# Graph attention stack ending in a hyperbolic neighbour aggregation

A Trainium2 kernel in raw Bass, and a series of changes to it. Each change is traced through the code, then its result is given.

The kernel runs graph layers over 2048 nodes with 64 features, with each engine following its own instruction stream and named semaphores ordering every exchange. The tensor engine writes products and transposes into eight PSUM banks, and the vector and scalar engines read them out, while GpSimd does elementwise work in SBUF. The final phase centres on a tile loop over `TILES3`. For each tile the tensor engine puts denominators in bank 0 and distances in bank 1, the vector engine clamps them, the scalar engine takes logarithms and exponentials, GpSimd subtracts, and the weights return to the tensor engine for sums in banks 4 to 7. The work buffers `wA` to `wD` have `NW` = 8 slots, and a slot is reused only after `sums` shows that the tile eight steps earlier is finished.

## The inputs

The reference program's inputs, by name, type and shape:

~~~text
x: float32 [2048, 64]
adj: int32 [2048, 2048]
L0_gnn_Qw: float32 [64, 512]
L0_gnn_Qb: float32 [512]
L0_gnn_Kw: float32 [64, 512]
L0_gnn_Kb: float32 [512]
L0_gnn_Vw: float32 [64, 512]
L0_gnn_Vb: float32 [512]
L0_gnn_a: float32 [8, 1024, 8]
L0_gnn_Pw: float32 [512, 64]
L0_gnn_Pb: float32 [64]
L1_gnn_w_k: float32 [64, 8]
L1_gnn_w_q: float32 [64, 8]
L2_gnn_W: float32 [64, 64]
L2_gnn_a: float32 [128, 1]
~~~

## The kernel

This version passes the check below. Parts that the changes do not touch are left out, as marked.

~~~python
import math
from contextlib import ExitStack
import concourse.bass as bass
from concourse import mybir
P = 128
ALU = mybir.AluOpType
ACT = mybir.ActivationFunctionType
AX = mybir.AxisListType
F32 = mybir.dt.float32
BF16 = mybir.dt.bfloat16
U8 = mybir.dt.uint8
I32 = mybir.dt.int32
LN_EPS = 1e-5
NORM_EPS = 1e-12
BALL_EPS = 1e-7
SLOPE = 0.2
HUGE = 3e38
ROW_CAP = 60.0
COL_CAP = 25.0
def gnn_stack(nc, x_d, adj_d, Qw, Qb, Kw, Kb, Vw, Vb, a_rel, Pw, Pb, w_k, w_q, W2, a2, out_d):
    N, D = x_d.shape
    NT = N // P
    H = a_rel.shape[2]
    DM = Qw.shape[1]
    DC = DM // P
    REL = 2
    E = w_k.shape[1]
    HALF = 512
    TW = 2 * HALF
    NB = N // TW
    PARTS = 3
    DA = D + 1
    DX = D + 2
    RING = 16
    BLOCKS = N // HALF
    PER_HEAD = BLOCKS * NT
    SLOTS = 6
    TRIO = 3
    MAIN, DEN = 6, 7
    BLKS = 4
    NINE = PARTS * PARTS
    STAGED = 16
    NQ = 2 * REL * H
    ctx = ExitStack()
    with ctx:
        def sb(name, shape, dt=F32):
            return ctx.enter_context(nc.sbuf_tensor(name, shape, dt))
# ... lines 48 to 69 left out
        at = [0]
        def part(n, shape=None):
            v = big[:, at[0]:at[0] + n]
            at[0] += n
            return v
# ... lines 75 to 89 left out
        DR = HALF // 32
# ... lines 91 to 108 left out
        NADJ = RING * HALF * 2 // N
        eT = big[:, :].rearrange("p (t n) -> p t n", t=NT)
        Q_PART, K_PART = (0, 1, 0, 2, 0, 1), (0, 0, 1, 0, 2, 1)
        ER = len(Q_PART) * E
# ... lines 113 to 115 left out
        KQ = NT * 2 * E
# ... lines 117 to 123 left out
        Y = [y[:, :, :], h[:, :, 0:D], y[:, :, :], h[:, :, 0:D]]
        APPS = len(Y)
        TB = HALF // P
# ... lines 127 to 130 left out
        NW = 8
# ... lines 132 to 141 left out
        ps = ctx.enter_context(nc.psum_tensor("ps", [P, 8, HALF], F32))
        psb = ps[:, :, :].rearrange("p b n -> p (b n)").bitcast(BF16).rearrange("p (b n) -> p b n", b=8)
        split_d = nc.dram_tensor("split_scratch", [NQ, PARTS, N], BF16, kind="Internal").ap()
        m_d = nc.dram_tensor("max_scratch", [H, N], F32, kind="Internal").ap()
        m2_d = nc.dram_tensor("max2_scratch", [1, N], F32, kind="Internal").ap()
        den_d = nc.dram_tensor("den_scratch", [H * BLOCKS, 4, HALF], F32, kind="Internal").ap()
        rden_d = nc.dram_tensor("rden_scratch", [H * BLOCKS, HALF], F32, kind="Internal").ap()
        names = """x_in w_in a_in l12_in staged0 staged1 vrow_in0 vrow_in1 vrow2 rows_out out_done ids ids2
            ones dve_chain adj_turned adj_copied adj_copied_b ln_var ln_std h_ready h_turned hT_ready
            w_turned w_copied wa_done wall_ready s_done mx_done mx_read mxrow mxb tab_in tab_ready split_ready
            split_turned split_copied m_turned m_copied m_out vw_done vw_ready vp_done vp_read v_scaled
            based crossed relus floored selected products denned main_free den_free den_dma den_in rden_ready rden_dma rrow_in0 rrow_in1 normed added
            last_den last_rows acc_rows out_turned fold_ready x_ready kq_done kq_ready kqn_done big_ready kq_t big_b big_s
            big_bias e_scores e_exp e_masked e_products y_read y_turned y_ready y_products wh_done
            wh_ready s2_done gated products2 denned2 half2_out acc2_out den2_out den2_turned
            x2 den dis den_c dis_c logs ratio ratioc un l1 l2 art scl scl_e wgt wm3 turned3
            mirrored sums z_turned th_in th h3_ready h2_ready beta_ready s2_scaled v_ready h_dot coef_ready
            h_scaled g_turned g_read g_read_b""".split()
        s = {n: ctx.enter_context(nc.semaphore(n)) for n in names}
        adj_in = [ctx.enter_context(nc.semaphore(f"adj_in{n}")) for n in range(NADJ)]
        staged = [s["staged0"], s["staged1"]]
        vrow_in = [s["vrow_in0"], s["vrow_in1"]]
        rrow_in = [s["rrow_in0"], s["rrow_in1"]]
        def bc(v, n=D):
            return v.unsqueeze(2).to_broadcast([P, NT, n])
        TILES0 = H * PER_HEAD
        BY_ROW = H * BLOCKS - 2
        VISITS = -(-TILES0 // TRIO)
        UNITS = TILES0 // 4 * 3
        def units(v):
            return min(max(9 * (v - 3) // 4, 0), UNITS)
        def trio(v):
            return range(TRIO * v, min(TRIO * v + TRIO, TILES0)) if 0 <= v < VISITS else ()
        LAST = next(v for v in range(2 * VISITS) if units(v) == UNITS)
        block = ctx.enter_context(nc.Block())
        @block.sync
        def _(sp):
# ... lines 179 to 185 left out
            sp.dma_start(pw[:, :, :], Pw.rearrange("(c p) n -> p c n", p=P)).then_inc(s["a_in"], 16)
            sp.dma_start(pb[:, :], Pb.rearrange("(o n) -> o n", o=1).to_broadcast([P, D])).then_inc(s["l12_in"], 16)
            sp.dma_start(wkq[:, 0:E], w_k).then_inc(s["l12_in"], 16)
            sp.dma_start(wkq[:, E:2 * E], w_q).then_inc(s["l12_in"], 16)
            sp.dma_start(w2[:, :], W2).then_inc(s["l12_in"], 16)
            with nc.allow_non_contiguous_dma(reason="128 values"):
                sp.dma_start(a12[:, :], a2.rearrange("(c p) o -> p (c o)", c=2)).then_inc(s["l12_in"], 16)
            sp.wait_ge(s["m_copied"], 1)
            sp.dma_start(m_d.rearrange("h (t n) -> (h t) n", n=P), mT[:, :]).then_inc(s["m_out"], 16)
# ... lines 195 to 199 left out
            def stage_row(head):
                sp.dma_start(vrow[:, head % 2, :], m_d[head:head + 1, :].to_broadcast([P, N])).then_inc(vrow_in[head % 2], 16)
            def stage_rows(head, q):
                b, g, w = head % 2, q // 2, q % 2
                r0 = 32 * g + NINE * w
                sp.dma_start(op_l[r0:r0 + NINE, b, :],
                             split_d[(2 + w) * H + head, :, :].unsqueeze(1).to_broadcast([PARTS, PARTS, N]))\
                    .then_inc(staged[b], 16)
                sp.dma_start(op_r[r0:r0 + NINE, b, :],
                             split_d[w * H + head, :, :].unsqueeze(0).to_broadcast([PARTS, PARTS, N]))\
                    .then_inc(staged[b], 16)
            def stage_slot(n, c):
                head, q = (n + BLOCKS + 1) // BLOCKS, (n + 1) % BLOCKS * 3 + c
                if 2 <= head < H:
                    if q == 0:
                        stage_row(head)
                    elif q < 9:
                        stage_rows(head, q - 1)
# ... lines 218 to 245 left out
        PROLOGUE = [("hT", 0), ("fold", 0), ("adj", 0), ("s", 0), ("adj", 1), ("value", 0), ("max", 0), ("adj", 2),
# ... lines 247 to 253 left out
        MIRROR = [c > jt // (HALF // P) for jt, c in TILES3]
        MIRRORS = [sum(MIRROR[:k + 1]) for k in range(n3)]
        LAG_T, LAG_M, LAG_S = 4, 5, 6
        LAG_E = 3
        LAG_W, LAG_P = 5, 7
        @block.gpsimd
        def _(pool):
            pool.memset(ident[:, :], 0.0).then_inc(s["ids"], 1)
            pool.memset(identb[:, :], 0.0).then_inc(s["ids"], 1)
            pool.wait_ge(s["ids"], 2)
            for m in (ident, identb):
                pool.affine_select(out=m[:, :], in_=m[:, :], compare_op=ALU.not_equal, fill=1.0, base=0,
                                   pattern=[[-1, P]], channel_multiplier=1).then_inc(s["ids2"], 1)
            for t in range(NADJ):
                pool.dma_start(adjb[:, t, :], adj_d[t * P:(t + 1) * P, :]).then_inc(adj_in[t], 16)
            pool.memset(onesf[:, :], 1.0).then_inc(s["ones"], 1)
            for t in range(NADJ, NT):
                pool.wait_ge(s["adj_turned"], 2 * (t - NADJ + 1))
                pool.dma_start(adjb[:, t % NADJ, :], adj_d[t * P:(t + 1) * P, :])\
                    .then_inc(adj_in[t % NADJ], 16)
            def scale_values(head):
                pool.tensor_tensor(vp[:, head, :, :], vp[:, head, :, :], q0[:, head, :].unsqueeze(2).to_broadcast([P, NT, D]),
                                   ALU.mult).then_inc(s["v_scaled"], 1)
            def normalise(n):
                i0 = n % BLOCKS * HALF
                pool.wait_ge(s["main_free"], n + 1)
                pool.wait_ge(rrow_in[n % 2], 16 * (n // 2 + 1))
                dst = accT[:, i0:i0 + HALF] if n < BLOCKS else blk[:, n % BLKS, :]
                pool.tensor_tensor(dst, blk[:, n % BLKS, :], rrow[:, n % 2, :], ALU.mult).then_inc(s["normed"], 1)
            pool.wait_ge(s["vp_read"], NT)
            pool.wait_ge(s["tab_ready"], 1)
            scale_values(0)
            pool.wait_ge(s["adj_turned"], 2 * NT)
            for k in range(TILES0):
                head, jt, i0 = k // PER_HEAD, k % NT, k // NT % BLOCKS * HALF
                if k % PER_HEAD == 0:
                    pool.wait_ge(vrow_in[head % 2], 16 * (head // 2 + 1))
                if k >= RING and k % 4 == 0:
                    pool.wait_ge(s["denned"], (k - RING) // 4 + 1)
                pool.tensor_scalar(ring[:, k % RING, :], vrow[:, head % 2, i0:i0 + HALF], HUGE,
                                   g0[:, head, jt:jt + 1], ALU.min, ALU.max).then_inc(s["based"], 1)
                if k % PER_HEAD == 8 and head + 1 < H:
                    scale_values(head + 1)
                if k % NT == 14 and 0 <= k // NT - 2 < BY_ROW:
                    normalise(k // NT - 2)
            for k in range(n3 + 1):
                if k < n3:
                    u = k % NW
                    pool.wait_ge(s["logs"], 2 * k + 2)
                    pool.tensor_tensor(wB[:, u, :], wB[:, u, :], wA[:, u, :], ALU.subtract).then_inc(s["ratio"], 1)
                if k >= 1:
                    u = (k - 1) % NW
                    pool.wait_ge(s["l2"], k)
                    pool.tensor_tensor(wD[:, u, :], wD[:, u, :], wC[:, u, :], ALU.subtract).then_inc(s["art"], 1)
            hf = h[:, :, 0:D]
            pool.wait_ge(s["beta_ready"], 1)
            pool.tensor_tensor(y[:, :, :], z[:, :, 0:D], bc(stat[:, 0, :]), ALU.mult).then_inc(s["s2_scaled"], 1)
            pool.wait_ge(s["v_ready"], 1)
            pool.tensor_tensor(work[:, :, :], hf, y[:, :, :], ALU.mult).then_inc(s["h_dot"], 1)
            pool.wait_ge(s["coef_ready"], 1)
            pool.tensor_tensor(work[:, :, :], hf, bc(stat[:, 4, :]), ALU.mult).then_inc(s["h_scaled"], 1)
        @block.vector
        def _(dve):
            chain = [0]
            def link(ins):
                chain[0] += 1
                ins.then_inc(s["dve_chain"], 1)
                dve.wait_ge(s["dve_chain"], chain[0])
            def ts(out, in_, s1, s2, o0, o1=None):
                if o1 is None:
                    return dve.tensor_scalar(out, in_, s1, None, o0)
                return dve.tensor_scalar(out, in_, s1, s2, o0, o1)
            def tt(out, a, b, op):
                return dve.tensor_tensor(out, a, b, op)
            roots = [0]
            def root(dst, var):
                ts(stat[:, 4, :], var, 1.0, None, ALU.mult).then_inc(s["ln_var"], 1)
                roots[0] += 1
                dve.wait_ge(s["ln_std"], roots[0])
                link(dve.reciprocal(stat[:, 6, :], stat[:, 5, :]))
                link(tt(stat[:, 6, :], stat[:, 6, :], var, ALU.mult))
                link(tt(stat[:, 6, :], stat[:, 6, :], stat[:, 5, :], ALU.add))
                link(ts(stat[:, 6, :], stat[:, 6, :], 0.5, None, ALU.mult))
                link(dve.reciprocal(dst, stat[:, 6, :]))
            def center(v):
                link(dve.reduce_sum(stat[:, 0, :], v, AX.X))
                link(dve.scalar_tensor_tensor(work[:, :, :], bc(stat[:, 0, :]), -1.0 / D, v, ALU.mult, ALU.add))
            def sum_squares(dst, v, scratch):
                link(tt(scratch, v, v, ALU.mult))
                link(dve.reduce_sum(dst, scratch, AX.X))
            def layer_norm(signal=None):
                center(x[:, :, :])
                sum_squares(stat[:, 1, :], work[:, :, :], h[:, :, 0:D])
                link(ts(stat[:, 1, :], stat[:, 1, :], 1.0 / D, LN_EPS, ALU.mult, ALU.add))
                root(stat[:, 2, :], stat[:, 1, :])
                r = dve.scalar_tensor_tensor(h[:, :, 0:D], work[:, :, :], 0.0, bc(stat[:, 2, :]), ALU.max, ALU.mult)
                if signal:
                    r.then_inc(s[signal], 1)
                else:
                    link(r)
            def split3(src, rem, dst):
                link(dve.tensor_copy(dst[:, :, 0, :], src))
                link(tt(rem, src, dst[:, :, 0, :], ALU.subtract))
                link(dve.tensor_copy(dst[:, :, 1, :], rem))
                link(tt(rem, rem, dst[:, :, 1, :], ALU.subtract))
                dve.tensor_copy(dst[:, :, 2, :], rem).then_inc(s["split_ready"], 1)
            def copy_h(n, rows):
                dve.wait_ge(s["h_turned"], n)
                dve.tensor_copy(hT[0:rows, 0:N // 2], ps[0:rows, 0:2, :].rearrange("p b n -> p (b n)"))\
                    .then_inc(s["hT_ready"], 1)
            dve.memset(h[:, :, D:DA], 1.0)
            dve.wait_ge(s["x_in"], 16)
            layer_norm("h_ready")
            dve.wait_ge(s["w_turned"], 1)
            for n in range(3):
                r = dve.tensor_copy(wT[:, n, :, :], ps[:, 4 + n, 0:DC * P].rearrange("p (c n) -> p c n", c=DC)[:, :, 0:DA])
# ... lines 370 to 380 left out
            RH = REL * H
            dve.reduce_max(small[:, 0:RH], s_nat[:, RH:2 * RH, :], AX.X).then_inc(s["mx_done"], 1)
            dve.wait_ge(s["mx_read"], 1)
            link(dve.reduce_max(small[0:RH, 20:21], ps[0:RH, 7, 0:P], AX.X))
            ts(small[0:RH, 24:24 + RH], ident[0:RH, 0:RH], small[0:RH, 20:21], None, ALU.mult).then_inc(s["mxrow"], 1)
            dve.wait_ge(s["mxb"], 1)
            link(dve.tensor_copy(small[:, 40:40 + RH], ps[:, 7, P:P + RH]))
# ... lines 388 to 398 left out
            link(tt(m_nat[:, 0:H, :], m_nat[:, H:RH, :], m_nat[:, 0:H, :], ALU.subtract))
            ts(etab[:, 3 * RH:3 * RH + H, :], m_nat[:, 0:H, :], ROW_CAP, None, ALU.min).then_inc(s["tab_in"], 1)
            dve.wait_ge(s["tab_ready"], 1)
            grow, col = etab[:, 3 * RH:3 * RH + H, :], etab[:, 2 * RH + H:3 * RH, :]
# ... lines 403 to 412 left out
            HB = NT // 2
# ... lines 414 to 417 left out
            def select(k):
                jt, i0 = k % NT, k // NT % BLOCKS * HALF
                dve.wait_ge(s["based"], k + 1)
                dve.wait_ge(s["floored"], k + 1)
                dve.copy_predicated(ring[:, k % RING, :], mask[:, jt, i0:i0 + HALF], ps[:, k % SLOTS, :])\
                    .then_inc(s["selected"], 1)
            def reciprocal_row(n):
                b = n % 2
                dve.wait_ge(s["den_in"], 16 * (n + 1))
                link(dve.reduce_sum(rden0[:, 2 + b, :], den4[:, b, :, :].rearrange("p w n -> p n w"), AX.X))
                dve.reciprocal(rden0[:, b, :], rden0[:, 2 + b, :]).then_inc(s["rden_ready"], 1)
            def add_block(n):
                i0 = n % BLOCKS * HALF
                dve.wait_ge(s["normed"], n + 1)
                if n >= 2 * BLOCKS:
                    dve.wait_ge(s["added"], n - 2 * BLOCKS + 1)
                dve.tensor_tensor(accT[:, i0:i0 + HALF], accT[:, i0:i0 + HALF], blk[:, n % BLKS, :], ALU.add)\
                    .then_inc(s["added"], 1)
            dve.wait_ge(s["ids2"], 2)
            link(tt(fold2[:, 0:D], ident[:, 0:D], ident[:, D:2 * D], ALU.add))
            dve.reduce_sum(fold2[:, D:D + 1], ident[:, 0:P:32], AX.X).then_inc(s["fold_ready"], 1)
            for k in range(TILES0):
                select(k)
# ... lines 441 to 444 left out
                if k == TILES0 // 2:
                    dve.wait_ge(s["l12_in"], 16 * 5)
                    link(tt(x[:, :, :], x[:, :, :], pb[:, :].unsqueeze(1).to_broadcast([P, NT, D]), ALU.add))
            dve.wait_ge(s["last_den"], 1)
# ... lines 449 to 484 left out
            dve.wait_ge(s["big_s"], 1)
            ts(small[:, 6:7], ps[:, 5, 2 * P:2 * P + 1], -1.0, None, ALU.mult).then_inc(s["big_bias"], 1)
            for k in range(n1):
                jt, b = TILES1[k]
                e = eT[:, jt, b * TW:(b + 1) * TW]
                dve.wait_ge(s["e_exp"], k + 1)
                tt(e, e, mask[:, jt, b * TW:(b + 1) * TW], ALU.mult).then_inc(s["e_masked"], 1)
            def take_y(n, c):
                dve.wait_ge(s["y_turned"], n * BLOCKS + c + 1)
# ... lines 494 to 507 left out
            for n in range(APPS):
# ... lines 509 to 511 left out
                if weight is not None:
                    dve.wait_ge(s["y_ready"], (n + 1) * BLOCKS)
                    link(dve.scalar_tensor_tensor(x[:, :, :], Y[n], weight, x[:, :, :], ALU.mult, ALU.add))
            dve.wait_ge(s["w_turned"], 2)
            dve.tensor_copy(w2T[:, :], ps[0:D, 4, 0:D]).then_inc(s["w_copied"], 1)
            dve.wait_ge(s["wa_done"], 2)
# ... lines 518 to 530 left out
            ts(tab2[:, 1, :], s2v[:, 1, :], 1.0 - SLOPE, None, ALU.mult)
            ts(tab2[:, 2, :], s2v[:, 1, :], SLOPE, None, ALU.mult).then_inc(s["tab_in"], 1)
            dve.wait_ge(s["m_turned"], 2)
            dve.tensor_copy(mT[0:NT, :], ps[0:NT, 4, 0:P]).then_inc(s["m_copied"], 1)
# ... lines 535 to 553 left out
            link(tt(y[:, :, :], ps[:, 0:2, :].rearrange("p b (t d) -> p (b t) d", d=D), bc(stat[:, 3, :]), ALU.mult))
            ts(work[:, :, :], y[:, :, :], 0.0, None, ALU.min).then_inc(s["x2"], 1)
            link(dve.scalar_tensor_tensor(x[:, :, :], y[:, :, :], 0.0, x[:, :, :], ALU.max, ALU.add))
            dve.wait_ge(s["x2"], 2)
            link(dve.scalar_tensor_tensor(x[:, :, :], work[:, :, :], 1.0, x[:, :, :], ALU.subtract, ALU.add))
            layer_norm("h3_ready")
            dve.wait_ge(s["h3_ready"], 1)
            link(tt(work[:, :, :], h[:, :, 0:D], h[:, :, 0:D], ALU.mult))
            link(dve.reduce_sum(h[:, :, DA:DX].rearrange("p t o -> p (t o)"), work[:, :, :], AX.X))
            for v in range(2):
                dve.memset(g3[:, v, :, D + v:D + v + 1], 1.0)
                r = dve.tensor_copy(g3[:, v, :, D + 1 - v:D + 2 - v], h[:, :, DA:DX])
            r.then_inc(s["h_ready"], 1)
            for dst, bank, sem, n in ((lhs3, 0, s["h_turned"], 4), (rden, 4, s["g_turned"], 1), (rdis, 0, s["g_turned"], 2)):
                dve.wait_ge(sem, n)
                dve.tensor_copy(dst[0:DX, 0:TW], ps[0:DX, bank:bank + 2, :].rearrange("p b n -> p (b n)"))\
                    .then_inc(s["g_read"], 1)
            top = 1.0 - 1e-5
            for k in range(n3 + LAG_M):
                if k >= LAG_M and MIRROR[k - LAG_M]:
                    m = k - LAG_M
                    u, (jt, c) = m % NW, TILES3[m]
                    j0 = c * (HALF // P)
                    dve.wait_ge(s["turned3"], MIRRORS[m])
                    tt(wA[:, u, :].rearrange("p (j n) -> p j n", n=P),
                       ps[:, 2, :].rearrange("p (j n) -> p j n", n=P),
                       mask[:, j0:j0 + HALF // P, jt * P:(jt + 1) * P], ALU.mult).then_inc(s["mirrored"], 1)
                if k < n3:
                    u = k % NW
                    if k >= NW:
                        dve.wait_ge(s["sums"], k - NW + 1)
                    dve.wait_ge(s["den"], k + 1)
                    ts(wA[:, u, :], ps[:, 0, :], BALL_EPS, top, ALU.max, ALU.mult).then_inc(s["den_c"], 1)
                    dve.wait_ge(s["dis"], k + 1)
                    ts(wB[:, u, :], ps[:, 1, :], BALL_EPS, 1.0 / top, ALU.max, ALU.mult)\
                        .then_inc(s["dis_c"], 1)
                if 2 <= k < n3 + 2:
                    u = (k - 2) % NW
                    dve.wait_ge(s["un"], k - 1)
                    dve.scalar_tensor_tensor(wB[:, u, :], wB[:, u, :], 0.5, wA[:, u, :], ALU.mult, ALU.subtract)\
                        .then_inc(s["scl"], 1)
                if 3 <= k < n3 + 3:
                    m = k - 3
                    u, (jt, c) = m % NW, TILES3[m]
                    dve.wait_ge(s["scl_e"], m + 1)
                    dve.wait_ge(s["art"], m + 1)
                    tt(wD[:, u, :], ps[:, 3, :], wD[:, u, :], ALU.mult).then_inc(s["wgt"], 1)
                    dve.wait_ge(s["wgt"], m + 1)
                    tt(wC[:, u, :], wD[:, u, :], mask[:, jt, c * HALF:(c + 1) * HALF], ALU.mult).then_inc(s["wm3"], 1)
            dve.wait_ge(s["sums"], n3)
            dve.tensor_copy(yT[0:DX, 0:TW], ps[0:DX, 4:6, :].rearrange("p b n -> p (b n)")).then_inc(s["y_read"], 1)
            dve.wait_ge(s["z_turned"], 1)
            link(dve.tensor_copy(z[:, :, :], ps[:, 0:4, :].rearrange("p b (t d) -> p (b t) d", d=P)[:, :, 0:DX]))
            hf, n2 = h[:, :, 0:D], h[:, :, DA:DX].rearrange("p t o -> p (t o)")
            S2, S1, S3 = z[:, :, 0:D], z[:, :, D], z[:, :, DA]
            def dot(dst, a, b):
                link(tt(w3[:, :, :], a, b, ALU.mult))
                link(dve.reduce_sum(dst, w3[:, :, :], AX.X))
            beta, c2 = stat[:, 0, :], stat[:, 1, :]
            yy = small[:, 40:40 + NT]
            ts(beta, n2, -1.0, 1.0, ALU.mult, ALU.add).then_inc(s["beta_ready"], 1)
            dve.wait_ge(s["beta_ready"], 1)
            link(ts(c2, beta, BALL_EPS, None, ALU.max))
            dot(stat[:, 2, :], hf, S2)
            link(dve.scalar_tensor_tensor(stat[:, 2, :], stat[:, 2, :], -2.0, S1, ALU.mult, ALU.add))
            link(tt(stat[:, 2, :], stat[:, 2, :], S3, ALU.add))
            link(tt(work[:, :, :], hf, bc(stat[:, 2, :]), ALU.mult))
            dve.wait_ge(s["s2_scaled"], 1)
            link(tt(y[:, :, :], y[:, :, :], work[:, :, :], ALU.subtract))
            ts(y[:, :, :], y[:, :, :], 0.5, None, ALU.mult).then_inc(s["v_ready"], 1)
            dve.wait_ge(s["v_ready"], 1)
            dot(yy, y[:, :, :], y[:, :, :])
            link(ts(stat[:, 3, :], yy, 1e-30, None, ALU.max))
            root(stat[:, 7, :], stat[:, 3, :])
            link(tt(stat[:, 6, :], stat[:, 6, :], c2, ALU.mult))
            link(ts(stat[:, 6, :], stat[:, 6, :], BALL_EPS, None, ALU.max))
            link(dve.reciprocal(stat[:, 7, :], stat[:, 6, :]))
            link(tt(stat[:, 7, :], stat[:, 7, :], c2, ALU.mult))
            dve.reciprocal(stat[:, 3, :], stat[:, 7, :]).then_inc(s["th_in"], 1)
            dve.wait_ge(s["h_dot"], 1)
            link(dve.reduce_sum(stat[:, 2, :], work[:, :, :], AX.X))
            dve.wait_ge(s["th"], 1)
            link(tt(stat[:, 5, :], stat[:, 5, :], stat[:, 7, :], ALU.mult))
            link(tt(stat[:, 2, :], stat[:, 2, :], stat[:, 5, :], ALU.mult))
# ... lines 638 to 644 left out
            link(dve.reciprocal(stat[:, 2, :], stat[:, 2, :]))
            tt(stat[:, 4, :], stat[:, 4, :], stat[:, 2, :], ALU.mult).then_inc(s["coef_ready"], 1)
            link(tt(stat[:, 2, :], beta, stat[:, 2, :], ALU.mult))
            link(tt(stat[:, 2, :], stat[:, 2, :], stat[:, 5, :], ALU.mult))
            link(tt(y[:, :, :], y[:, :, :], bc(stat[:, 2, :]), ALU.mult))
            link(tt(x[:, :, :], x[:, :, :], y[:, :, :], ALU.add))
            dve.wait_ge(s["h_scaled"], 1)
            tt(x[:, :, :], x[:, :, :], work[:, :, :], ALU.add).then_inc(s["x_ready"], 4)
        @block.scalar
        def _(act):
            def root(n):
                act.wait_ge(s["ln_var"], n)
                act.activation(stat[:, 5, :], stat[:, 4, :], ACT.Sqrt).then_inc(s["ln_std"], 1)
            def copy_h(n, rows):
                act.wait_ge(s["h_turned"], n)
                act.activation(hT[0:rows, N // 2:N], ps[0:rows, 2:4, :].rearrange("p b n -> p (b n)"), ACT.Copy)\
                    .then_inc(s["hT_ready"], 1)
            HB = NT // 2
            def adj_out(t, w):
                act.wait_ge(s["adj_turned"], 2 * t + w + 1)
                act.activation(mask[:, w * HB:(w + 1) * HB, t * P:(t + 1) * P],
                               psb[:, 2 * (t % 2) + w, :].rearrange("p (j n) -> p j n", n=P),
                               ACT.Copy).then_inc(s["adj_copied_b"], 1)
            def value_out(t):
                act.wait_ge(s["vp_done"], t + 1)
                act.activation(vp[:, :, t, :], ps[:, 5 + t % 2, :].rearrange("p (h d) -> p h d", h=H), ACT.Copy)\
                    .then_inc(s["vp_read"], 1)
            root(1)
            for kind, t in PROLOGUE:
# ... lines 674 to 681 left out
                elif kind == "tab":
                    act.wait_ge(s["tab_in"], 1)
                    act.activation(etab[:, :, :], etab[:, :, :], ACT.Exp).then_inc(s["tab_ready"], 1)
            def main_out(n):
                act.wait_ge(s["products"], (n + 1) * NT // 2)
                if n >= BLKS:
                    m = n - BLKS
                    if m < BLOCKS:
                        act.wait_ge(s["normed"], m + 1)
                    else:
                        act.wait_ge(s["added"], m - BLOCKS + 1)
                act.activation(blk[:, n % BLKS, :], ps[:, MAIN, :], ACT.Copy).then_inc(s["main_free"], 1)
            def den_out(n):
                act.wait_ge(s["denned"], (n + 1) * NT // 4)
                if n >= 2:
                    act.wait_ge(s["den_dma"], 16 * (n - 1))
                act.activation(den_t[:, n % 2, :], ps[:, DEN, :], ACT.Copy).then_inc(s["den_free"], 1)
            for v in range(LAST):
                for k in trio(v):
                    act.wait_ge(s["crossed"], k + 1)
                    act.activation(ps[:, k % SLOTS, :], ps[:, k % SLOTS, :], ACT.Relu, scale=-1.0).then_inc(s["relus"], 1)
                for u in range(units(v), units(v + 1)):
                    if u % 12 == 10:
# ... lines 705 to 713 left out
            act.wait_ge(s["big_b"], 1)
            act.activation(small[0:1, 5:6], small[0:1, 4:5], ACT.Sqrt, scale=1.0 / E).then_inc(s["big_b"], 1)
            act.preload_act_table_set("natural_log_exp_and_others")
            act.wait_ge(s["big_bias"], 1)
            for k in range(n1):
                (jt, b), p2 = TILES1[k], k % 2
                act.wait_ge(s["e_scores"], k + 1)
                act.activation(eT[:, jt, b * TW:(b + 1) * TW], ps[:, 2 * p2:2 * p2 + 2, :].rearrange("p b n -> p (b n)"),
                               ACT.Exp, bias=small[:, 6:7], scale=1.0 / math.sqrt(E)).then_inc(s["e_exp"], 1)
            for n in range(APPS):
                for c in range(BLOCKS):
# ... lines 725 to 733 left out
            act.wait_ge(s["tab_in"], 2)
            act.activation(tab2[:, :, :], tab2[:, :, :], ACT.Exp).then_inc(s["tab_ready"], 1)
            for c in range(BLOCKS):
                act.wait_ge(s["products2"], (NT // 2 - 1) * BLOCKS + c + 1)
                act.activation(half2[0:D, c, :], ps[D:2 * D, c, :], ACT.Copy).then_inc(s["half2_out"], 1)
            for c in range(BLOCKS):
                act.wait_ge(s["denned2"], (NT // 4 - 1) * BLOCKS + c + 1)
                act.activation(hT[:, c * HALF:(c + 1) * HALF], ps[:, 4 + c, :], ACT.Copy).then_inc(s["den2_out"], 1)
            act.wait_ge(s["x2"], 1)
            act.activation(work[:, :, :], work[:, :, :], ACT.Exp).then_inc(s["x2"], 1)
            root(5)
            act.preload_act_table_set("natural_log_exp_and_others")
            act.wait_ge(s["h3_ready"], 1)
            for v in range(2):
                act.activation(g3[:, v, :, 0:D], h[:, :, 0:D], ACT.Copy, scale=-2.0).then_inc(s["h2_ready"], 1)
            for dst, bank, sem, n in ((lhs3, 2, s["h_turned"], 4), (rden, 6, s["g_turned"], 1), (rdis, 2, s["g_turned"], 2)):
                act.wait_ge(sem, n)
                act.activation(dst[0:DX, TW:N], ps[0:DX, bank:bank + 2, :].rearrange("p b n -> p (b n)"), ACT.Copy)\
                    .then_inc(s["g_read_b"], 1)
            for k in range(n3 + 2):
                if k < n3:
                    u = k % NW
                    act.wait_ge(s["den_c"], k + 1)
                    act.activation(wA[:, u, :], wA[:, u, :], ACT.Ln).then_inc(s["logs"], 1)
                    act.wait_ge(s["dis_c"], k + 1)
                    act.activation(wB[:, u, :], wB[:, u, :], ACT.Ln).then_inc(s["logs"], 1)
                if 1 <= k <= n3:
                    u = (k - 1) % NW
                    act.wait_ge(s["ratio"], k)
                    act.activation(wB[:, u, :], wB[:, u, :], ACT.Relu, scale=-1.0).then_inc(s["ratioc"], 1)
                    act.wait_ge(s["ratioc"], k)
                    act.activation(wC[:, u, :], wB[:, u, :], ACT.Exp, scale=-0.5).then_inc(s["un"], 1)
                    act.wait_ge(s["un"], k)
                    act.activation(wD[:, u, :], wC[:, u, :], ACT.Ln, bias=1.0, scale=1.0 - 1e-5).then_inc(s["l1"], 1)
                    act.wait_ge(s["l1"], k)
                    act.activation(wC[:, u, :], wC[:, u, :], ACT.Ln, bias=1.0, scale=-(1.0 - 1e-5)).then_inc(s["l2"], 1)
                if k >= 2:
                    u = (k - 2) % NW
                    act.wait_ge(s["scl"], k - 1)
                    if k >= 3:
                        act.wait_ge(s["wgt"], k - 2)
                    act.activation(ps[:, 3, :], wB[:, u, :], ACT.Exp).then_inc(s["scl_e"], 1)
            act.wait_ge(s["sums"], n3)
            act.activation(yT[0:DX, TW:N], ps[0:DX, 6:8, :].rearrange("p b n -> p (b n)"), ACT.Copy).then_inc(s["y_read"], 1)
            root(6)
            act.wait_ge(s["th_in"], 1)
            act.activation(stat[:, 5, :], stat[:, 3, :], ACT.Tanh).then_inc(s["th"], 1)
        @block.tensor
        def _(pe):
            def turn(dst_bank, src, rows, sem, n=NT):
                for t in range(n):
                    r = pe.transpose(ps[0:rows, dst_bank + t // 4, t % 4 * P:(t % 4 + 1) * P], src(t), ident[:, :])
                r.then_inc(sem, 1)
            pe.wait_ge(s["ids2"], 2)
            pe.wait_ge(s["w_in"], 16 * 6)
            for n in range(3):
                for c in range(DC):
                    r = pe.transpose(ps[:, 4 + n, c * P:c * P + DA], wload[:, n, c * P:(c + 1) * P], ident[0:DA, 0:DA])
            r.then_inc(s["w_turned"], 1)
            RH = REL * H
            HB = NT // 2
            nblk = NQ * PARTS * NT // P
            def adj_in_rows(t):
# ... lines 797 to 800 left out
                else:
                    pe.wait_ge(s["adj_copied_b"], min(2 * (before + 1), HB + before + 1))
                    if before >= HB:
                        pe.wait_ge(s["adj_copied"], before + 1 - HB)
# ... lines 805 to 810 left out
            def features():
                pe.wait_ge(s["h_ready"], 1)
                turn(0, lambda t: h[:, t, 0:DA], DA, s["h_turned"])
# ... lines 814 to 828 left out
            def score_vectors():
                pe.wait_ge(s["hT_ready"], 2)
                pe.wait_ge(s["wall_ready"], 1)
                for t in range(NT):
                    m = pe.matmul(ps[:, 4, t * NQ:(t + 1) * NQ], hT[0:DA, t * P:(t + 1) * P], wall[:, :],
                                  start=True, stop=True)
                m.then_inc(s["s_done"], 1)
            def value_rows(t):
                pe.wait_ge(s["vw_ready"], 1)
                if t >= 2:
                    pe.wait_ge(s["vp_read"], t - 1)
                pe.matmul(ps[:, 5 + t % 2, :], hT[0:DA, t * P:(t + 1) * P], wload[:, 2, :], start=True, stop=True)\
                    .then_inc(s["vp_done"], 1)
            def maxima(step):
                if step == 0:
                    pe.wait_ge(s["mx_done"], 1)
                    pe.transpose(ps[0:RH, 7, 0:P], small[:, 0:RH], ident[:, :]).then_inc(s["mx_read"], 1)
                elif step == 1:
                    pe.wait_ge(s["mxrow"], 1)
# ... lines 848 to 875 left out
            def cross(k):
                g = 32 * (k % 4)
                head, jt, i0 = k // PER_HEAD, k % NT, k // NT % BLOCKS * HALF
                if k % PER_HEAD == 0:
                    pe.wait_ge(staged[head % 2], 16 * STAGED * (head // 2 + 1))
                if k >= SLOTS:
                    pe.wait_ge(s["selected"], k - SLOTS + 1)
                pe.matmul(ps[:, k % SLOTS, :], op_l[g:g + 2 * NINE, head % 2, jt * P:(jt + 1) * P],
                          op_r[g:g + 2 * NINE, head % 2, i0:i0 + HALF], start=True, stop=True).then_inc(s["crossed"], 1)
            def raise_floor(k):
                g = 32 * (k % 4)
                head, jt, i0 = k // PER_HEAD, k % NT, k // NT % BLOCKS * HALF
                pe.wait_ge(s["relus"], k + 1)
                pe.matmul(ps[:, k % SLOTS, :], op_l[g:g + NINE, head % 2, jt * P:(jt + 1) * P],
                          op_r[g:g + NINE, head % 2, i0:i0 + HALF], start=False, stop=True,
                          skip_group_check=True).then_inc(s["floored"], 1)
# ... lines 892 to 902 left out
            def denominators(u):
                head, n, jt = u // PER_HEAD, u // NT, u % NT
                if jt == 0 and n >= 1:
                    pe.wait_ge(s["den_free"], n)
                for w in range(4):
                    m = pe.matmul(ps[32 * w:32 * (w + 1), DEN, :], q0[:, head, jt + w:jt + w + 1].to_broadcast([P, 32]),
                                  ring[:, (u + w) % RING, :], start=(jt == 0), stop=(jt == NT - 4))
                m.then_inc(s["denned"], 1)
# ... lines 911 to 917 left out
                for k in trio(v):
                    cross(k)
                for u in range(units(v), units(v + 1)):
                    if u % 3 < 2:
                        aggregate(4 * (u // 3) + 2 * (u % 3))
                    else:
                        denominators(4 * (u // 3))
            pe.wait_ge(s["selected"], TILES0)
            pe.wait_ge(s["fold_ready"], 1)
            pe.wait_ge(s["added"], BY_ROW - BLOCKS)
            for t in range(NT):
                m = pe.matmul(ps[:, t // 8, t % 8 * D:(t % 8 + 1) * D], accT[:, t * P:(t + 1) * P], fold2[:, 0:D],
                              start=True, stop=True)
            m.then_inc(s["acc_rows"], 1)
            pe.wait_ge(s["den_free"], BY_ROW + 2)
            for c in range(8):
                m = pe.matmul(ps[:, 3, c:c + 1], den_t[:, c // 4, c % 4 * P:(c % 4 + 1) * P], fold2[:, D:D + 1],
                              start=True, stop=True)
            m.then_inc(s["last_den"], 1)
# ... lines 937 to 978 left out
            def turn_y(n, c):
                pe.wait_ge(s["y_read"], n * BLOCKS + c + 1)
                if n >= 1:
                    pe.wait_ge(s["y_ready"], (n - 1) * BLOCKS + c + 1)
                for j in range(TB):
                    r = pe.transpose(ps[:, c, j * P:(j + 1) * P], yT[:, (c * TB + j) * P:(c * TB + j + 1) * P], ident[:, :])
                r.then_inc(s["y_turned"], 1)
# ... lines 986 to 1001 left out
            turn_y(APPS - 1, BLOCKS - 1)
            pe.transpose(ps[0:D, 4, 0:D], w2[:, :], ident[0:D, 0:D]).then_inc(s["w_turned"], 1)
            pe.wait_ge(s["w_copied"], 2)
            pe.matmul(ps[0:D, 5, 0:2], w2T[:, :], a12[:, :], start=True, stop=True).then_inc(s["wa_done"], 1)
# ... lines 1006 to 1016 left out
            pe.wait_ge(s["mx_done"], 3)
            pe.transpose(ps[0:1, 4, 0:P], small[:, 0:1], ident[:, :]).then_inc(s["mx_read"], 1)
            pe.wait_ge(s["mxrow"], 2)
            pe.matmul(ps[:, 4, P:P + 1], onesf[0:1, :], small[0:1, 20:21], start=True, stop=True).then_inc(s["mxb"], 1)
            pe.wait_ge(s["tab_ready"], 2)
            pe.transpose(ps[0:NT, 4, 0:P], tab2[:, 0, :], ident[:, :]).then_inc(s["m_turned"], 1)
            pe.wait_ge(s["m_copied"], 2)
            pe.wait_ge(s["wh_ready"], 1)
# ... lines 1025 to 1049 left out
            pe.wait_ge(s["h_ready"], 4)
            pe.wait_ge(s["h2_ready"], 2)
            turn(0, lambda t: h[:, t, :], DX, s["h_turned"])
            turn(4, lambda t: g3[:, 0, t, :], DX, s["g_turned"])
# ... lines 1054 to 1058 left out
            for k in range(n3 + LAG_S):
                if k < n3:
                    jt, c = TILES3[k]
                    for bank, rhs, sem, read in ((0, rden, s["den"], s["den_c"]), (1, rdis, s["dis"], s["dis_c"])):
                        if k >= 1:
                            pe.wait_ge(read, k)
                        pe.matmul(ps[:, bank, :], lhs3[0:DX, jt * P:(jt + 1) * P], rhs[0:DX, c * HALF:(c + 1) * HALF],
                                  start=True, stop=True).then_inc(sem, 1)
                m = k - LAG_T
                if 0 <= m < n3 and MIRROR[m]:
                    pe.wait_ge(s["wgt"], m + 1)
                    if MIRRORS[m] > 1:
                        pe.wait_ge(s["mirrored"], MIRRORS[m] - 1)
                    for j in range(HALF // P):
                        r = pe.transpose(ps[:, 2, j * P:(j + 1) * P], wD[:, m % NW, j * P:(j + 1) * P],
                                         ident[:, :])
                    r.then_inc(s["turned3"], 1)
                m = k - LAG_S
                if m >= 0:
                    u, (jt, c) = m % NW, TILES3[m]
                    pe.wait_ge(s["wm3"], m + 1)
                    r = pe.matmul(ps[0:DX, 4 + c, :], h[:, jt, :], wC[:, u, :], start=(jt == 0),
                                  stop=(jt == (c + 1) * (HALF // P) - 1))
                    if MIRROR[m]:
                        pe.wait_ge(s["mirrored"], MIRRORS[m])
                        for j in range(HALF // P):
                            r = pe.matmul(ps[0:DX, 4 + jt * P // HALF, jt * P % HALF:jt * P % HALF + P],
                                          h[:, c * (HALF // P) + j, :], wA[:, u, j * P:(j + 1) * P],
                                          start=False, stop=False)
                    r.then_inc(s["sums"], 1)
            pe.wait_ge(s["y_read"], APPS * BLOCKS + 2)
            for t in range(NT):
                r = pe.transpose(ps[:, t // 4, t % 4 * P:t % 4 * P + DX], yT[0:DX, t * P:(t + 1) * P], ident[0:DX, 0:DX])
            r.then_inc(s["z_turned"], 1)
_INS = ['x', 'adj', 'L0_gnn_Qw', 'L0_gnn_Qb', 'L0_gnn_Kw', 'L0_gnn_Kb', 'L0_gnn_Vw', 'L0_gnn_Vb', 'L0_gnn_a',
        'L0_gnn_Pw', 'L0_gnn_Pb', 'L1_gnn_w_k', 'L1_gnn_w_q', 'L2_gnn_W', 'L2_gnn_a']
def kernel(**inputs):
# ... lines 1096 to 1101 left out
    for name in _INS:
        a = _np.ascontiguousarray(inputs[name])
        arrays[f"in_{name}_dram"] = a
        args.append(nc.dram_tensor(f"in_{name}_dram", a.shape, _mybir.dt.from_np(a.dtype), kind="ExternalInput").ap())
    out = nc.dram_tensor("out_dram", inputs["x"].shape, _mybir.dt.float32, kind="ExternalOutput").ap()
# ... lines 1107 to 1110 left out
~~~

## The check

Each version is built for the chip and then run in the instruction-level simulator with its race detector on. The run must end, and the outputs must be finite and agree with the reference within bounds. A version can fail by a data race (a PSUM bank conflict among them), a semaphore race, a deadlock, NaN or inf, wrong values, a read of memory that it has not written, or a refusal by the build. The simulator fills memory that was never written with NaN and refuses most reads of bytes that still belong to an earlier tile.

## Change 1, to the kernel above

~~~diff
--- before.py
+++ after.py
@@ -154,7 +154,7 @@
             last_den last_rows acc_rows out_turned fold_ready x_ready kq_done kq_ready kqn_done big_ready kq_t big_b big_s
             big_bias e_scores e_exp e_masked e_products y_read y_turned y_ready y_products wh_done
             wh_ready s2_done gated products2 denned2 half2_out acc2_out den2_out den2_turned
-            x2 den dis den_c dis_c logs ratio ratioc un l1 l2 art scl scl_e wgt wm3 turned3
+            x2 den dis den_c dis_c logs ratio un l1 l2 art scl scl_e wgt wm3 turned3
             mirrored sums z_turned th_in th h3_ready h2_ready beta_ready s2_scaled v_ready h_dot coef_ready
             h_scaled g_turned g_read g_read_b""".split()
         s = {n: ctx.enter_context(nc.semaphore(n)) for n in names}
@@ -564,11 +564,11 @@
                 dve.memset(g3[:, v, :, D + v:D + v + 1], 1.0)
                 r = dve.tensor_copy(g3[:, v, :, D + 1 - v:D + 2 - v], h[:, :, DA:DX])
             r.then_inc(s["h_ready"], 1)
-            for dst, bank, sem, n in ((lhs3, 0, s["h_turned"], 4), (rden, 4, s["g_turned"], 1), (rdis, 0, s["g_turned"], 2)):
+            for dst, bank, sem, n in ((lhs3, 0, s["h_turned"], 3), (rden, 4, s["g_turned"], 1), (rdis, 0, s["g_turned"], 2)):
                 dve.wait_ge(sem, n)
                 dve.tensor_copy(dst[0:DX, 0:TW], ps[0:DX, bank:bank + 2, :].rearrange("p b n -> p (b n)"))\
                     .then_inc(s["g_read"], 1)
-            top = 1.0 - 1e-5
+            top2 = (1.0 - 1e-5) ** 2
             for k in range(n3 + LAG_M):
                 if k >= LAG_M and MIRROR[k - LAG_M]:
                     m = k - LAG_M
@@ -583,15 +583,18 @@
                     if k >= NW:
                         dve.wait_ge(s["sums"], k - NW + 1)
                     dve.wait_ge(s["den"], k + 1)
-                    ts(wA[:, u, :], ps[:, 0, :], BALL_EPS, top, ALU.max, ALU.mult).then_inc(s["den_c"], 1)
-                    dve.wait_ge(s["dis"], k + 1)
-                    ts(wB[:, u, :], ps[:, 1, :], BALL_EPS, 1.0 / top, ALU.max, ALU.mult)\
-                        .then_inc(s["dis_c"], 1)
+                    ts(wD[:, u, :], ps[:, 0, :], BALL_EPS, top2, ALU.max, ALU.mult).then_inc(s["den_c"], 1)
                 if 2 <= k < n3 + 2:
                     u = (k - 2) % NW
                     dve.wait_ge(s["un"], k - 1)
-                    dve.scalar_tensor_tensor(wB[:, u, :], wB[:, u, :], 0.5, wA[:, u, :], ALU.mult, ALU.subtract)\
+                    dve.scalar_tensor_tensor(wB[:, u, :], wB[:, u, :], -0.5, wA[:, u, :], ALU.mult, ALU.subtract)\
                         .then_inc(s["scl"], 1)
+                if k < n3:
+                    u = k % NW
+                    dve.wait_ge(s["dis"], k + 1)
+                    dve.wait_ge(s["den_c"], k + 1)
+                    dve.scalar_tensor_tensor(wB[:, u, :], ps[:, 1, :], BALL_EPS, wD[:, u, :], ALU.max, ALU.min)\
+                        .then_inc(s["dis_c"], 1)
                 if 3 <= k < n3 + 3:
                     m = k - 3
                     u, (jt, c) = m % NW, TILES3[m]
@@ -620,7 +623,7 @@
             link(tt(work[:, :, :], hf, bc(stat[:, 2, :]), ALU.mult))
             dve.wait_ge(s["s2_scaled"], 1)
             link(tt(y[:, :, :], y[:, :, :], work[:, :, :], ALU.subtract))
-            ts(y[:, :, :], y[:, :, :], 0.5, None, ALU.mult).then_inc(s["v_ready"], 1)
+            ts(y[:, :, :], y[:, :, :], 0.5 * (1.0 - 1e-5), None, ALU.mult).then_inc(s["v_ready"], 1)
             dve.wait_ge(s["v_ready"], 1)
             dot(yy, y[:, :, :], y[:, :, :])
             link(ts(stat[:, 3, :], yy, 1e-30, None, ALU.max))
@@ -652,9 +655,9 @@
             tt(x[:, :, :], x[:, :, :], work[:, :, :], ALU.add).then_inc(s["x_ready"], 4)
         @block.scalar
         def _(act):
-            def root(n):
+            def root(n, of=slice(0, NT)):
                 act.wait_ge(s["ln_var"], n)
-                act.activation(stat[:, 5, :], stat[:, 4, :], ACT.Sqrt).then_inc(s["ln_std"], 1)
+                act.activation(stat[:, 5, of], stat[:, 4, of], ACT.Sqrt).then_inc(s["ln_std"], 1)
             def copy_h(n, rows):
                 act.wait_ge(s["h_turned"], n)
                 act.activation(hT[0:rows, N // 2:N], ps[0:rows, 2:4, :].rearrange("p b n -> p (b n)"), ACT.Copy)\
@@ -754,15 +757,13 @@
                 if k < n3:
                     u = k % NW
                     act.wait_ge(s["den_c"], k + 1)
-                    act.activation(wA[:, u, :], wA[:, u, :], ACT.Ln).then_inc(s["logs"], 1)
+                    act.activation(wA[:, u, :], wD[:, u, :], ACT.Ln).then_inc(s["logs"], 1)
                     act.wait_ge(s["dis_c"], k + 1)
                     act.activation(wB[:, u, :], wB[:, u, :], ACT.Ln).then_inc(s["logs"], 1)
                 if 1 <= k <= n3:
                     u = (k - 1) % NW
                     act.wait_ge(s["ratio"], k)
-                    act.activation(wB[:, u, :], wB[:, u, :], ACT.Relu, scale=-1.0).then_inc(s["ratioc"], 1)
-                    act.wait_ge(s["ratioc"], k)
-                    act.activation(wC[:, u, :], wB[:, u, :], ACT.Exp, scale=-0.5).then_inc(s["un"], 1)
+                    act.activation(wC[:, u, :], wB[:, u, :], ACT.Exp, scale=0.5).then_inc(s["un"], 1)
                     act.wait_ge(s["un"], k)
                     act.activation(wD[:, u, :], wC[:, u, :], ACT.Ln, bias=1.0, scale=1.0 - 1e-5).then_inc(s["l1"], 1)
                     act.wait_ge(s["l1"], k)
~~~

This change puts the clamped denominators in `wD`, replaces the `Relu` and `ratioc` with a `min`, flips two log scales, rescales `y`, gives `root` a column range, and lowers the vector engine's `h_turned` wait for `lhs3` to 3. Two things are to be checked: whether `h_turned` at 3 means banks 0 and 1 hold the last transposes of `h`, and whether `wD` keeps the denominators until `Ln` reads them.

`turn` puts one increment on the last of its 16 transposes, so `turn(0, lambda t: h[:, t, :], DX, s["h_turned"])` adds exactly 1. The scalar engine's half of the `lhs3` copy reads banks 2 and 3 of that same turn and still waits for 4, so the count stands at 3 before the turn starts. The tensor engine begins it after `h_ready` at 4 and `h2_ready` at 2; the vector engine's `lhs3` copy raises neither, only `g_read`. Its wait at 3 is already met, so it can read bank 0 while the transposes write bank 0, both on partitions 0 to 65. No semaphore orders them, and the Trainium skill's PSUM page says that such a meeting raises an error and can return wrong data.

`wD` does hold. `Ln` reads it after `den_c`; the next writer, the `Ln` with `bias=1.0`, follows `ratio`, which GpSimd raises after `logs` at `2 * k + 2`. The second of those logs waited for `dis_c`, raised by the `min`. The fault is the bank 0 read.

Verdict: it fails with a data race.

Result: the version failed with a data race.

~~~text
PsumBankConflict: PSUM bank conflict (core 0): PE WRITE(ps) and the earlier DVE READ(ps) both use PSUM bank 0, partitions 0-31, and nothing orders them: the earlier instruction is DVE instruction #877 and engine PE is only synchronized with DVE instructions through #876. Two engines may not access one 2048-byte PSUM bank within the same 32-partition quadrant at the same time, reads included and whether or not their bytes overlap (here partitions 0-65 on DVE and 0-65 on PE): the bank is one single-ported RAM per partition and the hardware does not arbitrate. On trn2 the NEFF runs to completion and NRT reports TRAINIUM_NC_ERROR_TYPE_PSUM_COLLISION (NRT_EXEC_COMPLETED_WITH_ERR, code 1004), a colliding read can return corrupted data and a colliding Activation or DVE write is mostly dropped; measured for every pairing of a PE write, an Activation read or write and a DVE read or write in one block, clean across quadrants and across banks. Order the two with a semaphore wait, or put them on different banks. (neuron-cc's scheduler fences such pairs, in a pass concourse does not run; Tile serializes the accesses to each PSUM bank.)
[cut]
~~~

## Change 2, to the kernel above

~~~diff
--- before.py
+++ after.py
@@ -620,7 +620,7 @@
             link(tt(work[:, :, :], hf, bc(stat[:, 2, :]), ALU.mult))
             dve.wait_ge(s["s2_scaled"], 1)
             link(tt(y[:, :, :], y[:, :, :], work[:, :, :], ALU.subtract))
-            ts(y[:, :, :], y[:, :, :], 0.5, None, ALU.mult).then_inc(s["v_ready"], 1)
+            ts(y[:, :, :], y[:, :, :], 0.5 * (1.0 - 1e-5), None, ALU.mult).then_inc(s["v_ready"], 1)
             dve.wait_ge(s["v_ready"], 1)
             dot(yy, y[:, :, :], y[:, :, :])
             link(ts(stat[:, 3, :], yy, 1e-30, None, ALU.max))
~~~

This change multiplies `y` by `0.5 * (1.0 - 1e-5)` instead of `0.5` just before `v_ready` is raised. Two things are to be checked: whether the output stays within bounds of the reference with this factor while the tile loop still applies `top` and `1.0 / top`, and whether `v_ready` still orders the write of `y` before `dot` and the `h_dot` product read it.

The tile loop yields the weight 2·artanh(v)/(v·den) with v = min(`top`, sqrt(dis/den)): `top` enters once through `wA`, once through `1.0 / top`, and cancels. The new factor is therefore not compensated, and `y` shrinks by 1e-5 of itself. After `root`, `stat[:, 6, :]` is |y|, and the following lines form t = max(|y|·c2, `BALL_EPS`)/c2 and scale `y` by tanh(t)/t. Where t is the floor the result is linear in `y`; elsewhere its length is tanh(|y|), whose relative slope is at most 1. The scaled `y` thus moves by at most 1e-5 of itself, less than the maximum of 165 ULP, up to about 2e-5, that the Trainium skill's ScalarE page measures for the `Exp` already inside every weight. The values stay in bounds.

The edited `ts` still carries `.then_inc(s["v_ready"], 1)`. The vector engine waits for `v_ready` at 1 before `dot`, and GpSimd waits for the same count before it multiplies `hf` by `y` and raises `h_dot`. Both reads follow the completed write.

Verdict: it passes the check.

Result: the version passed the check.

## Change 3, on top of change 2

~~~diff
--- before.py
+++ after.py
@@ -154,7 +154,7 @@
             last_den last_rows acc_rows out_turned fold_ready x_ready kq_done kq_ready kqn_done big_ready kq_t big_b big_s
             big_bias e_scores e_exp e_masked e_products y_read y_turned y_ready y_products wh_done
             wh_ready s2_done gated products2 denned2 half2_out acc2_out den2_out den2_turned
-            x2 den dis den_c dis_c logs ratio ratioc un l1 l2 art scl scl_e wgt wm3 turned3
+            x2 den dis den_c dis_c logs ratio un l1 l2 art scl scl_e wgt wm3 turned3
             mirrored sums z_turned th_in th h3_ready h2_ready beta_ready s2_scaled v_ready h_dot coef_ready
             h_scaled g_turned g_read g_read_b""".split()
         s = {n: ctx.enter_context(nc.semaphore(n)) for n in names}
@@ -568,7 +568,7 @@
                 dve.wait_ge(sem, n)
                 dve.tensor_copy(dst[0:DX, 0:TW], ps[0:DX, bank:bank + 2, :].rearrange("p b n -> p (b n)"))\
                     .then_inc(s["g_read"], 1)
-            top = 1.0 - 1e-5
+            top2 = (1.0 - 1e-5) ** 2
             for k in range(n3 + LAG_M):
                 if k >= LAG_M and MIRROR[k - LAG_M]:
                     m = k - LAG_M
@@ -583,15 +583,18 @@
                     if k >= NW:
                         dve.wait_ge(s["sums"], k - NW + 1)
                     dve.wait_ge(s["den"], k + 1)
-                    ts(wA[:, u, :], ps[:, 0, :], BALL_EPS, top, ALU.max, ALU.mult).then_inc(s["den_c"], 1)
-                    dve.wait_ge(s["dis"], k + 1)
-                    ts(wB[:, u, :], ps[:, 1, :], BALL_EPS, 1.0 / top, ALU.max, ALU.mult)\
-                        .then_inc(s["dis_c"], 1)
+                    ts(wD[:, u, :], ps[:, 0, :], BALL_EPS, top2, ALU.max, ALU.mult).then_inc(s["den_c"], 1)
                 if 2 <= k < n3 + 2:
                     u = (k - 2) % NW
                     dve.wait_ge(s["un"], k - 1)
-                    dve.scalar_tensor_tensor(wB[:, u, :], wB[:, u, :], 0.5, wA[:, u, :], ALU.mult, ALU.subtract)\
+                    dve.scalar_tensor_tensor(wB[:, u, :], wB[:, u, :], -0.5, wA[:, u, :], ALU.mult, ALU.subtract)\
                         .then_inc(s["scl"], 1)
+                if k < n3:
+                    u = k % NW
+                    dve.wait_ge(s["dis"], k + 1)
+                    dve.wait_ge(s["den_c"], k + 1)
+                    dve.scalar_tensor_tensor(wB[:, u, :], ps[:, 1, :], BALL_EPS, wD[:, u, :], ALU.max, ALU.min)\
+                        .then_inc(s["dis_c"], 1)
                 if 3 <= k < n3 + 3:
                     m = k - 3
                     u, (jt, c) = m % NW, TILES3[m]
@@ -754,15 +757,13 @@
                 if k < n3:
                     u = k % NW
                     act.wait_ge(s["den_c"], k + 1)
-                    act.activation(wA[:, u, :], wA[:, u, :], ACT.Ln).then_inc(s["logs"], 1)
+                    act.activation(wA[:, u, :], wD[:, u, :], ACT.Ln).then_inc(s["logs"], 1)
                     act.wait_ge(s["dis_c"], k + 1)
                     act.activation(wB[:, u, :], wB[:, u, :], ACT.Ln).then_inc(s["logs"], 1)
                 if 1 <= k <= n3:
                     u = (k - 1) % NW
                     act.wait_ge(s["ratio"], k)
-                    act.activation(wB[:, u, :], wB[:, u, :], ACT.Relu, scale=-1.0).then_inc(s["ratioc"], 1)
-                    act.wait_ge(s["ratioc"], k)
-                    act.activation(wC[:, u, :], wB[:, u, :], ACT.Exp, scale=-0.5).then_inc(s["un"], 1)
+                    act.activation(wC[:, u, :], wB[:, u, :], ACT.Exp, scale=0.5).then_inc(s["un"], 1)
                     act.wait_ge(s["un"], k)
                     act.activation(wD[:, u, :], wC[:, u, :], ACT.Ln, bias=1.0, scale=1.0 - 1e-5).then_inc(s["l1"], 1)
                     act.wait_ge(s["l1"], k)
~~~

This change writes the clamped denominators to `wD`, bounds `wB` by them with a `min` in place of the `Relu` and `ratioc`, and adjusts the signs and constants of the log arithmetic. Two things are to be checked: whether `wD[:, u, :]` has no pending reader when written and survives until its last read, and whether the new signs and `top2` match the factor on `y`.

Before writing slot `u`, the vector engine waits for `sums` at `k - NW + 1`, so tile k - 8 is finished: its matmul waited for `wm3`, after the vector reads of `wD`, and its mirror transpose was issued earlier. The Trainium skill's TensorE page states that MATMULs complete in program order. For k < 8 the loop has no earlier tile in the slot. The denominators have two readers, the `min` and the first `Ln`, both waiting for `den_c` at `k + 1`. The next write is the `Ln` with `bias=1.0`, after `ratio`; GpSimd raises that after `logs` at `2 * k + 2`, hence after the first `Ln` and, through `dis_c`, after the `min`. `wD` survives.

The `min` bounds `wB` by den·`top2`, so the difference ln wB - ln wA behind `ratio` is now at most zero, and zero where the bound acts. `scale=0.5` gives the same un as the `Relu` path. The exponent -0.5·ratio - ln(den·`top2`) makes each weight larger than before by the factor 1/(1 - 1e-5). `S1`, `S2` and `S3` are linear in the weights, as is `y` before its scaling, so the factor `1.0 - 1e-5` on `y` cancels it.

Verdict: it passes the check.

Result: the version passed the check.

## Change 4, on top of change 3

~~~diff
--- before.py
+++ after.py
@@ -776,7 +776,7 @@
                     act.activation(ps[:, 3, :], wB[:, u, :], ACT.Exp).then_inc(s["scl_e"], 1)
             act.wait_ge(s["sums"], n3)
             act.activation(yT[0:DX, TW:N], ps[0:DX, 6:8, :].rearrange("p b n -> p (b n)"), ACT.Copy).then_inc(s["y_read"], 1)
-            root(6)
+            root(9)
             act.wait_ge(s["th_in"], 1)
             act.activation(stat[:, 5, :], stat[:, 3, :], ACT.Tanh).then_inc(s["th"], 1)
         @block.tensor
@@ -925,6 +925,8 @@
                         denominators(4 * (u // 3))
             pe.wait_ge(s["selected"], TILES0)
             pe.wait_ge(s["fold_ready"], 1)
+            pe.wait_ge(s["l12_in"], 16 * 5)
+            pe.transpose(ps[0:D, 4, 0:D], w2[:, :], ident[0:D, 0:D]).then_inc(s["w_turned"], 1)
             pe.wait_ge(s["added"], BY_ROW - BLOCKS)
             for t in range(NT):
                 m = pe.matmul(ps[:, t // 8, t % 8 * D:(t % 8 + 1) * D], accT[:, t * P:(t + 1) * P], fold2[:, 0:D],
~~~

This change makes the scalar engine's last `root` call wait for `ln_var` at 9 instead of 6, and adds an earlier transpose of `w2` into bank 4 that increments `w_turned`. Two things are to be checked: whether `ln_var` reaches 9 exactly when that root's input is ready, and whether `w_turned` at 2 marks a transpose still in bank 4 when `w2T` is copied.

The vector engine's `root` raises `ln_var` once, then waits for `ln_std` at the same count, so `ln_var` leads by at most one. In the version it starts from, the scalar engine's last two calls wait for 5 and 6. After five answers the vector engine raises 6 and waits for `ln_std` at 6, which only `root(9)` could raise, while that call waits for 9. This is a circle, but it closes only after `sums` is complete, in the final phase. The other place is met sooner.

`w_turned` is raised first after the `wload` transposes, giving 1. The new transpose gives 2, and the one after `turn_y(APPS - 1, BLOCKS - 1)` gives 3. The `w2T` copy waits for 2, which the early transpose has met long before. The `y_turned` waits bring the vector engine only through that last `turn_y`. The third transpose can then write bank 4, partitions 0 to 63, while the copy reads the same bank and partitions, and the tensor engine's wait for `w_copied` comes only after that write. Nothing orders the pair.

Verdict: it fails with a data race.

Result: the version failed with a data race.

~~~text
PsumBankConflict: PSUM bank conflict (core 0): DVE READ(ps) and the earlier PE WRITE(ps) both use PSUM bank 4, partitions 0-31, and nothing orders them: the earlier instruction is PE instruction #2888 and engine DVE is only synchronized with PE instructions through #2887. Two engines may not access one 2048-byte PSUM bank within the same 32-partition quadrant at the same time, reads included and whether or not their bytes overlap (here partitions 0-63 on PE and 0-63 on DVE): the bank is one single-ported RAM per partition and the hardware does not arbitrate. On trn2 the NEFF runs to completion and NRT reports TRAINIUM_NC_ERROR_TYPE_PSUM_COLLISION (NRT_EXEC_COMPLETED_WITH_ERR, code 1004), a colliding read can return corrupted data and a colliding Activation or DVE write is mostly dropped; measured for every pairing of a PE write, an Activation read or write and a DVE read or write in one block, clean across quadrants and across banks. Order the two with a semaphore wait, or put them on different banks. (neuron-cc's scheduler fences such pairs, in a pass concourse does not run; Tile serializes the accesses to each PSUM bank.)
[cut]
~~~

## Change 5, on top of change 3

~~~diff
--- before.py
+++ after.py
@@ -772,7 +772,7 @@
                     u = (k - 2) % NW
                     act.wait_ge(s["scl"], k - 1)
                     if k >= 3:
-                        act.wait_ge(s["wgt"], k - 2)
+                        act.wait_ge(s["wm3"], k - 2)
                     act.activation(ps[:, 3, :], wB[:, u, :], ACT.Exp).then_inc(s["scl_e"], 1)
             act.wait_ge(s["sums"], n3)
             act.activation(yT[0:DX, TW:N], ps[0:DX, 6:8, :].rearrange("p b n -> p (b n)"), ACT.Copy).then_inc(s["y_read"], 1)
~~~

This change makes the scalar engine wait on `wm3` instead of `wgt`, at the same count, before it rewrites bank 3 with the next `Exp`. Two things are to be checked: whether `wm3` at `k - 2` implies that the vector engine has finished reading bank 3 for the earlier tile, and whether the vector engine can reach that increment without any later output of the scalar engine.

At its step k the scalar engine writes bank 3 for tile k - 2, and the bank's earlier reader is the `wD` product of tile k - 3, which raises `wgt` to k - 2. The vector engine then executes `dve.wait_ge(s["wgt"], m + 1)` with m = k - 3 and only afterwards issues the `wC` product that raises `wm3` to k - 2. So `wm3` at k - 2 implies `wgt` at k - 2, and the read of bank 3 has completed.

The vector engine makes that increment in its own iteration k. From the scalar engine it needs `un` at k - 1 and `scl_e` at k - 2, both issued in scalar step k - 1, and `art` at k - 2. GpSimd raises that `art` from the `l2` of tile k - 3, after the logs of tile k - 2, both issued in scalar step k - 2. All of these precede the new wait. The added multiplication by `mask` reads `wD` and `mask` and waits on nothing from the scalar engine. No circle forms, and the slower count only delays the next `Exp`.

Verdict: it passes the check.

Result: the version passed the check.

## Change 6, on top of change 3

~~~diff
--- before.py
+++ after.py
@@ -757,7 +757,7 @@
                 if k < n3:
                     u = k % NW
                     act.wait_ge(s["den_c"], k + 1)
-                    act.activation(wA[:, u, :], wD[:, u, :], ACT.Ln).then_inc(s["logs"], 1)
+                    act.activation(wA[:, u, :], wA[:, u, :], ACT.Ln).then_inc(s["logs"], 1)
                     act.wait_ge(s["dis_c"], k + 1)
                     act.activation(wB[:, u, :], wB[:, u, :], ACT.Ln).then_inc(s["logs"], 1)
                 if 1 <= k <= n3:
~~~

This change makes the scalar engine's first `Ln` of each tile read `wA` in place instead of reading `wD` and writing `wA`. Two things are to be checked: whether `wA[:, u, :]` holds the clamped denominators of tile `k` when `den_c` reaches `k + 1`, and whether all earlier accesses to that slot of `wA` have finished before `Ln` overwrites it.

In the version it starts from, the vector engine stores the clamped denominators with `ts(wD[:, u, :], ps[:, 0, :], ...)`, and that instruction raises `den_c`. So at `k + 1` the denominators of tile k are in `wD`, not in `wA`. For tiles 0 to 7 the loop has put nothing in the slot, so `Ln` takes whatever words lay there before, where a negative word gives NaN. From tile 8 the slot holds tile k - 8's logarithms or, for a mirrored tile, the product with `mask`. That product is zero wherever the mask is zero, and the logarithm of zero is not finite. No tile takes the logarithm of its own denominators.

The ordering is intact. The vector engine waits for `sums` at `k - NW + 1` before raising `den_c`; that count follows tile k - 8's mirrored matmuls, which read `wA` after waiting for `mirrored`. All earlier accesses are finished when `Ln` overwrites the slot. The fault is therefore one of contents: the first `Ln` works on unrelated words and yields nonfinite values.

Verdict: it produces NaN or inf.

Result: the version produced NaN or inf.

~~~text
NonfiniteError: dt.float32@big_set+6144:[[32768, 128], [1, 512]]_acted has 31850 nan elements, 48.5992431640625%
~~~
